# A change to a kernel

A Trainium2 kernel in Tile for eight cores. Each change is traced through the code before it is run; then its result is given, and at the end why.

## The inputs

From the reference program:

~~~python
kernel_name = 'mk_seq_postln_d1_jaxref_r4_90f761'
_drawn_inputs = setup_float32
def setup_float32(seed: int=0):
    np.random.seed(seed)
    _w = jnp.asarray
    def _L0_attn_setup():
        import jax, jax.numpy as jnp
        import numpy as np
        NUM_HEADS = 16
        ATT_WINDOW = 128
        GLOBAL_SIZE = 64
        key = jax.random.key(0)
        ks = jax.random.split(key, 10)
        B, S, HID = (1, 512, 256)
        w = lambda k: jax.random.normal(k, (HID, HID), jnp.float32) * 0.02
        b = lambda k: jax.random.normal(k, (HID,), jnp.float32) * 0.02
        return {'x': jax.random.normal(ks[0], (B, S, HID), jnp.float32), 'wq': w(ks[1]), 'bq': b(ks[2]), 'wk': w(ks[3]), 'bk': b(ks[4]), 'wv': w(ks[5]), 'bv': b(ks[6]), 'wo': w(ks[7]), 'bo': b(ks[8])}
    _L0_attn_in = _L0_attn_setup()
    def _L0_ffn_setup():
        import jax, jax.numpy as jnp
        import numpy as np
        B, T, D, E, H = (8, 512, 256, 8, 64)
        LN_EPS = 1e-05
        key = jax.random.key(0)
        ks = jax.random.split(key, 4)
        return {'x': jax.random.normal(ks[0], (B, T, D), dtype=jnp.float32), 'Wg': jax.random.normal(ks[1], (E, D), dtype=jnp.float32) * 0.02, 'ln_scale': jnp.ones((E, D), dtype=jnp.float32), 'ln_bias': jnp.zeros((E, D), dtype=jnp.float32), 'W1': jax.random.normal(ks[2], (E, D, H), dtype=jnp.float32) * 0.02, 'b1': jnp.zeros((E, H), dtype=jnp.float32), 'W2': jax.random.normal(ks[3], (E, H, D), dtype=jnp.float32) * 0.02, 'b2': jnp.zeros((E, D), dtype=jnp.float32)}
    _L0_ffn_in = _L0_ffn_setup()
    _d = {'L0_attn_x': _L0_attn_in['x'], 'L0_attn_wq': _L0_attn_in['wq'], 'L0_attn_bq': _L0_attn_in['bq'], 'L0_attn_wk': _L0_attn_in['wk'], 'L0_attn_bk': _L0_attn_in['bk'], 'L0_attn_wv': _L0_attn_in['wv'], 'L0_attn_bv': _L0_attn_in['bv'], 'L0_attn_wo': _L0_attn_in['wo'], 'L0_attn_bo': _L0_attn_in['bo'], 'L0_ffn_Wg': _L0_ffn_in['Wg'], 'L0_ffn_ln_scale': _L0_ffn_in['ln_scale'], 'L0_ffn_ln_bias': _L0_ffn_in['ln_bias'], 'L0_ffn_W1': _L0_ffn_in['W1'], 'L0_ffn_b1': _L0_ffn_in['b1'], 'L0_ffn_W2': _L0_ffn_in['W2'], 'L0_ffn_b2': _L0_ffn_in['b2']}
    _x0 = _d['L0_attn_x']
    _d['L0_attn_x'] = jax.random.normal(jax.random.fold_in(jax.random.key(0), 1), (2, 2048, 256), dtype=_x0.dtype)
    del _x0
    return _d
def setup_float32(seed=0):
    import zlib
    import numpy as np
    out = dict(_drawn_inputs(seed))
    spreads = {'L0_ffn_ln_scale': (1.0, 0.6),
     'L0_ffn_ln_bias': (0.0, 2.0),
     'L0_ffn_b1': (0.0, 0.8),
     'L0_ffn_b2': (0.0, 0.1)}
    factors = {'L0_attn_wq': 8.0,
     'L0_attn_bq': 8.0,
     'L0_attn_wk': 8.0,
     'L0_attn_bk': 40.745,
     'L0_attn_wv': 8.0,
     'L0_attn_bv': 4.929,
     'L0_attn_wo': 5.678,
     'L0_attn_bo': 5.328}
    for name, (base, spread) in spreads.items():
        noise = np.random.default_rng([zlib.crc32(name.encode()), seed]).standard_normal(out[name].shape)
        drawn = base * np.exp(spread * noise) if base else spread * noise
        out[name] = jnp.asarray(drawn.astype(out[name].dtype))
    for name, factor in factors.items():
        out[name] = (out[name] * factor).astype(out[name].dtype)
    return out
def setup_inputs():
    return {k: jnp.asarray(v).astype(jnp.bfloat16) for k, v in setup_float32(0).items()}
~~~

## The kernel

This version passes the check below. Lines that stand in the diff are not repeated here, as marked.

~~~python
from concourse import mybir, bass
from concourse.kernels.custom_comms.operand import get_peer_info
from concourse.libnrt import PhysicalAddress, logical_to_physical_core_id
BF = mybir.dt.bfloat16
F32 = mybir.dt.float32
ACT = mybir.ActivationFunctionType
OP = mybir.AluOpType
AX = mybir.AxisListType
ENG = mybir.EngineType
EPS = 1e-5
BIG = 1e30
def input_shard_spec():
    return {"L0_attn_x": ("core_a", ("core_b", "hbm"), None)}
def _peer(arm, rank):
    base = arm.logical - arm.logical % 8
    phys = logical_to_physical_core_id(base + rank, arm.node_id_4)
    return PhysicalAddress.from_phys(phys % 128, node_id=arm.node_id_4)
def _route(src, dst):
    i = get_peer_info(src, dst)
    return dict(pid=i.peer_pid, routing_id=i.peer_routing_id, dma_engine_mask=i.peer_dma_mask)
def _bits(src, dst):
    return bin(get_peer_info(src, dst).peer_dma_mask).count("1")
def kernel(tc, ins, outs):
    nc = tc.nc
    from contextlib import ExitStack
    with ExitStack() as es:
        sb = es.enter_context(tc.sbuf_pool(name="sb", bufs=1))
        work = es.enter_context(tc.sbuf_pool(name="work", bufs=4))
        psp = es.enter_context(tc.psum_pool(name="ps", bufs=8))
        gx = sb.tile([128, 4, 18], F32, name="gx")
        every = sb.tile([128, 8, 4, 256], BF, name="every")
        cc = es.enter_context(tc.collective(replica_groups=[list(range(8))], shared_outs=[gx[:], every[:]], sems=3))
        with tc.manual_schedule():
            _body(tc, nc, ins, outs, sb, work, psp, gx, every, cc)
def _body(tc, nc, ins, outs, sb, work, psp, gx, every, cc):
    out = outs[0]
    V, S, G, T = nc.vector, nc.scalar, nc.gpsimd, nc.tensor
    def bank(name, dt=F32):
        return psp.tile([128, 512 if dt == F32 else 1024], dt, name=name, tag="b")
    def st(name, shape, dt=BF):
        return sb.tile(shape, dt, name=name)
    g = {k[3:]: v[tuple(slice(None) for _ in v.shape)] for k, v in ins.items()}
# ... lines 43 to 61 stand in the diff
    dma(x_sb[:], x.rearrange("a (w p) f -> p (a w) f", p=128))
    for i, nm in enumerate(("attn_wk", "attn_wq")):
        dma(wsb[:, i], g[nm].rearrange("(o p) i -> p o i", p=128))
    for i, nm in enumerate(("attn_bk", "attn_bq")):
        dma(brows[4 * i : 4 * i + 4, :].rearrange("g (r s) -> g r s", s=32)[:, :, 0:16], g[nm].rearrange("(g r d) -> g r d", g=4, r=4))
    dma(brows[8:12, :], g["ffn_b1"].rearrange("(p e) h -> p (e h)", e=2))
# ... lines 68 to 126 stand in the diff
        n = 0
        for d in range(1, 4):
            t = (r // 4) * 4 + (r - d) % 4
            cc.remote_dma(gx[:, d, :], gx[:, 0, :], remote_sem=cc.sems[0], **_route(arm.pa, _peer(arm, t)))
# ... lines 131 to 168 stand in the diff
    eT = st("eT", [128, 4, 128])
    aT = st("aT", [128, 4, 2, 128])
# ... lines 171 to 179 stand in the diff
                T.matmul(sc[w][r][:, gg * 128 : gg * 128 + 128], lhsT=qT[q, gg, c], rhs=kT[q, gg, c], start=True, stop=True)
    def max_red(w):
# ... lines 182 to 236 stand in the diff
    for gg in range(4):
        T.matmul(pg3[:, gg], lhsT=qgx[:, gg].rearrange("p a b -> p (a b)"), rhs=kgA[:, gg], start=False, stop=True, skip_group_check=True)
    gmf = st("gmf", [64, 4], F32)
    V.tensor_reduce(out=gmf[:], in_=pg3, axis=AX.X, op=OP.max)
    V.scalar_tensor_tensor(out=gmx[:, :, 0:4], in0=gmf[:].unsqueeze(1).to_broadcast([64, 4, 4]), scalar=0.0, in1=r16[:].unsqueeze(2).to_broadcast([64, 4, 4]), op0=OP.max, op1=OP.mult)
    pgm = bank("pgm")
    T.matmul(pgm[:, 0:16], lhsT=gmx[:].rearrange("p a b -> p (a b)"), rhs=T16[:], start=True, stop=True)
# ... lines 244 to 271 stand in the diff
        for ih in range(2):
            T.matmul(o, lhsT=xsb[:, ih], rhs=wvT[:, ih].unsqueeze(1).to_broadcast([128, 2, 256]), start=ih == 0, stop=False)
        T.matmul(o, lhsT=tokr[:], rhs=bvr[:].unsqueeze(1).to_broadcast([1, 2, 256]), start=False, stop=False)
        T.matmul(p[:], lhsT=negones[:], rhs=pads(vp[:, 2 * h : 2 * h + 2].rearrange("p w a b -> p (w a) b")), start=False, stop=True)
# ... lines 276 to 284 stand in the diff
                T.matmul(t[r][:, gg * 128 : gg * 128 + 128], lhsT=kT[q, gg, c], rhs=qT[q, gg, c], start=True, stop=False, skip_group_check=True)
            for r in range(4):
                qq = slice(32 * r, 32 * r + 32)
                T.matmul(t[r][:, gg * 128 : gg * 128 + 128], lhsT=selm[qq, gg], rhs=mT[qq, w], start=False, stop=True, skip_group_check=True)
        pts[w] = []
        for r in range(4):
            pt = work.tile([128, 4, 128], BF, name="pt", bufs=12)
# ... lines 292 to 315 stand in the diff
            rows32 = slice(32 * j, 32 * j + 32)
# ... lines 317 to 324 stand in the diff
        T.matmul(a3[:, :, ::32], lhsT=ident[:], rhs=corr[:, w // 2, :, 4 * (w % 2) : 4 * (w % 2) + 4], start=False, stop=False, skip_group_check=True)
        for r in range(4):
            for den in range(2):
                for gg in range(4):
                    h = 4 * gg + r
                    j, hf = (h % 8) // 2, h // 8
                    rows32 = slice(32 * j, 32 * j + 32)
                    T.matmul(
                        a3[rows32, 2 * den + hf],
                        lhsT=onesp[:, h % 2].rearrange("p a b -> p (a b)") if den else vp[:, w, h // 2, (h % 2) * 32 : (h % 2) * 32 + 32],
                        rhs=pts[w][r][:, gg], start=False, stop=True, skip_group_check=True,
                    )
        rec = work.tile([128, 2, 256], F32, name="rec", bufs=2)
# ... lines 338 to 344 stand in the diff
    wog = st("wog", [128, 3, 2, 8])
# ... lines 346 to 409 stand in the diff
        k = 0
# ... lines 411 to 431 stand in the diff
            T.transpose(pt[:, hf * 128 : hf * 128 + 128], xh[:, w, hf * 128 : hf * 128 + 128], ident[:])
        V.tensor_copy(out=xhT[:, :, cols(w)], in_=pt[:, 0:256].rearrange("p (a t) -> p a t", a=2))
    lmx = st("lmx", [128, 2, 4], F32)
    msk = st("msk", [128, 4, 8], F32)
    mskb = st("mskb", [128, 4, 8])
    mskT = st("mskT", [8, 512])
    penT = st("penT", [8, 512])
    def gate(h):
        lg = plg[h][:, 0:16].rearrange("p (w e) -> p w e", w=2)
        ww = slice(2 * h, 2 * h + 2)
        V.tensor_reduce(out=lmx[:, 0, ww], in_=lg, axis=AX.X, op=OP.max)
        V.tensor_tensor(out=msk[:, ww], in0=lg, in1=lmx[:, 0, ww].unsqueeze(2).to_broadcast([128, 2, 8]), op=OP.is_ge)
        V.tensor_tensor(out=msk[:, ww], in0=msk[:, ww], in1=desc[:].unsqueeze(1).to_broadcast([128, 2, 8]), op=OP.mult)
        V.tensor_reduce(out=lmx[:, 1, ww], in_=msk[:, ww], axis=AX.X, op=OP.max)
        V.tensor_tensor(out=mskb[:, ww], in0=msk[:, ww], in1=lmx[:, 1, ww].unsqueeze(2).to_broadcast([128, 2, 8]), op=OP.is_equal)
        pmt = bank("pmt", BF)
        for w in (2 * h, 2 * h + 1):
# ... lines 449 to 455 stand in the diff
        for pp in range(4):
            p = bank("ph")
            T.matmul(p[:, 0:256], lhsT=selp[:, 2 * pp : 2 * pp + 2].rearrange("p e h -> p (e h)"), rhs=penT[:, c], start=True, stop=False)
            for ih in range(2):
                T.matmul(p[:, 0:256], lhsT=w1s[:, ih, 2 * pp : 2 * pp + 2].rearrange("p e h -> p (e h)"), rhs=xhT[:, ih, c], start=False, stop=ih == 1)
            S.activation(out=hT[:, pp, c], in_=p[:, 0:256], func=ACT.Gelu, bias=b1f[:, pp : pp + 1])
    def fin(w):
        p = bank("pz")
        T.matmul(p[:, 0:256], lhsT=ident[:], rhs=x1[:, w], start=True, stop=False)
        T.matmul(p[:, 0:256], lhsT=mskT[:, cols(w)], rhs=b2_sb[:], start=False, stop=False)
        for pp in range(4):
            T.matmul(p[:, 0:256], lhsT=hT[:, pp, cols(w)], rhs=w2_sb[:, pp], start=False, stop=pp == 3)
        V.bn_stats(out=stt[:, 1, w], in_=p[:, 0:256])
        V.bn_aggr(out=mv[:, 1, w], in_=stt[:, 1, w])
        V.tensor_scalar(out=ve2[:, w : w + 1], in0=mv[:, 1, w, 1:2], scalar1=EPS, scalar2=None, op0=OP.add)
        G.tensor_tensor(out=rs2[:, w : w + 1], in0=ve2[:, w : w + 1], in1=mhalf[:, 0:1], op=OP.pow)
        return p
    def yout(w, p):
        V.tensor_scalar(out=every[:, 0, w], in0=p[:, 0:256], scalar1=mv[:, 1, w, 0:1], scalar2=rs2[:, w : w + 1], op0=OP.subtract, op1=OP.mult)
    o = out.rearrange("b (c w p) f -> p (b c) w f", p=128, w=4)
    def send(h):
        for arm in tc.SwitchCoreId([ENG.Pool, ENG.SP], n=128):
            r = arm.logical % 8
            if r:
                cc.remote_dma(every[:, r, 2 * h : 2 * h + 2, :], every[:, 0, 2 * h : 2 * h + 2, :], remote_sem=cc.sems[1 + h], **_route(arm.pa, _peer(arm, 0)))
            else:
                nc.sync.dma_start(out=o[:, 0, 2 * h : 2 * h + 2], in_=every[:, 0, 2 * h : 2 * h + 2])
                n = sum(_bits(_peer(arm, s), arm.pa) for s in range(1, 8))
                cc.wait_inc(cc.sems[1 + h], n, acquire=[every[:, 1:, 2 * h : 2 * h + 2, :]])
                for w in (2 * h, 2 * h + 1):
                    nc.sync.dma_start(out=o[:, 1:, w, :], in_=every[:, 1:, w, :])
# ... lines 487 to 517 stand in the diff
    ffn(0)
    gate(1)
    xhtr(3)
    p0 = fin(0)
    p1 = fin(1)
    ffn(1)
    yout(0, p0)
    yout(1, p1)
    send(0)
    p2 = fin(2)
    p3 = fin(3)
    yout(2, p2)
    yout(3, p3)
    send(1)
~~~

## The check

Each version is built for the chip and then run in the instruction-level simulator with its race detector on. The run must end, and the outputs must be finite and agree with the reference within bounds. A version can fail by a data race, a semaphore race, a deadlock, NaN or inf, wrong values, a read of memory that it has not written, or a refusal by the build. The simulator fills memory that was never written with NaN and refuses most reads of bytes that still belong to an earlier tile. Tile gives a tile its slot at its first write; tiles of one tag take their slots in the order in which the code first writes them, while other ready work may be reordered; a deadlock over slots is found when the kernel is built.

## Change 1, to the kernel above

~~~diff
--- before.py
+++ after.py
@@ -43,19 +43,22 @@
     x = g["attn_x"]
     x_sb = st("x_sb", [128, 4, 256])
     wsb = st("wsb", [128, 4, 2, 256])
-    rows = st("rows", [25, 256])
+    rows = st("rows", [24, 256])
+    bor = st("bor", [2, 128])
     brows = st("brows", [12, 128])
     bvr = st("bvr", [1, 256])
     b2_sb = st("b2_sb", [8, 256])
     w1_sb = st("w1_sb", [128, 2, 8, 64])
     w2_sb = st("w2_sb", [128, 4, 256])
     ident = st("ident", [128, 128])
-    warm = st("warm", [128, 512])
+    warm = st("warm", [128, 256])
     wqk = st("wqk", [128, 2, 2, 16, 32])
+    ones = st("ones", [128, 128])
     V.memset(ident[:], 0.0)
     V.memset(warm[:], 0.0)
     V.memset(brows[:], 0.0)
     G.affine_select(out=ident[:], in_=ident[:], compare_op=OP.not_equal, fill=1.0, base=0, pattern=[[-1, 128]], channel_multiplier=1)
+    G.memset(wqk[:], 0.0)
     S.preload_act_table_set("natural_log_exp_and_others")
     def dma(o, i):
         nc.sync.dma_start(out=o, in_=i)
@@ -68,59 +71,86 @@
     dma(wsb[:, 2], g["attn_wv"].rearrange("(o p) i -> p o i", p=128))
     dma(bvr[:], g["attn_bv"].rearrange("(a f) -> a f", a=1))
     dma(wsb[:, 3], g["attn_wo"].rearrange("(o p) i -> p o i", p=128))
-    dma(rows[0:1, :], g["attn_bo"].rearrange("(a f) -> a f", a=1))
-    dma(rows[1:9, :], g["ffn_Wg"])
-    dma(rows[9:17, :], g["ffn_ln_scale"])
-    dma(rows[17:25, :], g["ffn_ln_bias"])
+    dma(bor[:], g["attn_bo"].rearrange("(a f) -> a f", a=2))
+    dma(rows[0:8, :], g["ffn_Wg"])
+    dma(rows[8:16, :], g["ffn_ln_scale"])
+    dma(rows[16:24, :], g["ffn_ln_bias"])
     for dh in range(2):
         dma(w1_sb[:, dh], g["ffn_W1"][:, dh * 128 : dh * 128 + 128, :].rearrange("e d h -> d e h"))
     dma(w2_sb[:], g["ffn_W2"].rearrange("(p e) h d -> (e h) p d", e=2))
     dma(b2_sb[:], g["ffn_b2"])
+    def filler(t, n):
+        for _ in range(n):
+            T.matmul(t[:, 0:256], lhsT=warm[:, 0:128], rhs=warm[:], start=True, stop=True, skip_group_check=True)
+    px = [bank("px", BF) for _ in range(2)]
     pwarm = bank("pwarm")
-    for _ in range(6):
-        T.matmul(pwarm[:], lhsT=warm[:, 0:128], rhs=warm[:], start=True, stop=True)
-    V.memset(wqk[:], 0.0)
-    ones = st("ones", [128, 128])
+    filler(pwarm, 11)
     V.memset(ones[:], 1.0)
-    tokr = st("tokr", [1, 128])
-    V.memset(tokr[:], 2048.0)
-    negones = st("negones", [128, 128])
-    V.memset(negones[:], -1.0)
-    onesp = st("onesp", [128, 2, 2, 16])
-    V.memset(onesp[:], 0.0)
-    V.memset(onesp[:, 0, 0, :], 1.0)
-    V.memset(onesp[:, 1, 1, :], 1.0)
-    navg = st("navg", [128, 128])
-    V.memset(navg[:], -1.0 / 256)
-    mhalf = st("mhalf", [128, 2], F32)
-    V.memset(mhalf[:], -0.5)
-    mpad = st("mpad", [128, 4, 4, 32])
-    V.memset(mpad[:], 0.0)
-    vp = st("vp", [128, 4, 8, 64])
-    V.memset(vp[:], 0.0)
-    vg = st("vg", [80, 8, 64])
-    V.memset(vg[:], 0.0)
+    sel4 = st("sel4", [128, 4])
+    m4 = st("m4", [128, 4])
+    r16 = st("r16", [64, 4])
+    T16 = st("T16", [64, 16])
+    sel16 = st("sel16", [128, 4, 4])
+    with nc.allow_low_precision("sums of zeros and ones"):
+        V.tensor_reduce(out=sel4[:], in_=ident[:].rearrange("p (r s) -> p s r", r=4)[:, 0:4], axis=AX.X, op=OP.add)
+        V.tensor_copy(out=sel16[:], in_=ident[:].rearrange("p (r s) -> p s r", r=4)[:, 0:4])
+        V.tensor_reduce(out=m4[:], in_=ident[:].rearrange("p (r s) -> p r s", r=4), axis=AX.X, op=OP.add)
+        V.tensor_reduce(out=r16[:], in_=ident[0:64, 0:64].rearrange("p (r s) -> p r s", r=4), axis=AX.X, op=OP.add, negate=True)
+        V.tensor_reduce(out=T16[:], in_=ident[0:64, 0:64].rearrange("p (r t) -> p t r", r=4), axis=AX.X, op=OP.add)
+    selm = st("selm", [128, 4, 128])
+    bd = st("bd", [128, 16, 16])
+    bden = st("bden", [128, 256])
+    selp = st("selp", [8, 8, 64])
+    S.activation(out=selm[:], in_=sel4[:].unsqueeze(2).to_broadcast([128, 4, 128]), func=ACT.Copy)
+    S.activation(out=bd[:], in_=sel16[:].rearrange("p g r -> p (g r)").unsqueeze(2).to_broadcast([128, 16, 16]), func=ACT.Copy)
+    S.activation(out=bden[:].rearrange("p (a b) -> p a b", a=16), in_=sel16[:].rearrange("p g r -> p (g r)").unsqueeze(2).to_broadcast([128, 16, 16]), func=ACT.Copy, scale=1920.0)
+    S.activation(out=selp[:], in_=ident[0:8, 0:8].unsqueeze(2).to_broadcast([8, 8, 64]), func=ACT.Copy, scale=BIG)
+    C = st("C", [128, 2, 2, 128])
+    V.memset(C[:], -1.0 / 256)
+    for i in range(2):
+        V.tensor_tensor(out=C[:, i, i], in0=C[:, i, i], in1=ident[:], op=OP.add)
+    L = st("L", [4, 16, 16])
+    R = st("R", [4, 80])
+    V.memset(R[:], 0.0)
+    V.tensor_copy(out=L[:].rearrange("p a (w i) -> p a w i", w=4), in_=ident[0:4, 0:4].unsqueeze(1).unsqueeze(3).to_broadcast([4, 16, 4, 4]))
+    V.tensor_scalar(out=R[:, 0:16].rearrange("p (w i) -> p w i", w=4), in0=ident[0:4, 0:4].unsqueeze(2).to_broadcast([4, 4, 4]), scalar1=-BIG, scalar2=None, op0=OP.mult)
+    V.tensor_scalar(out=R[:, 64:80].rearrange("p (w i) -> p w i", w=4), in0=ident[0:4, 0:4].unsqueeze(2).to_broadcast([4, 4, 4]), scalar1=-1.0, scalar2=BIG, op0=OP.add, op1=OP.mult)
     gmx = st("gmx", [64, 4, 32])
     V.memset(gmx[:], 0.0)
+    mpad = st("mpad", [128, 4, 4, 32])
+    G.memset(mpad[:], 0.0)
+    vp = st("vp", [128, 4, 8, 64])
+    G.memset(vp[:], 0.0)
+    vg = st("vg", [80, 8, 64])
+    G.memset(vg[:], 0.0)
     kgB = st("kgB", [128, 4, 80], F32)
-    V.memset(kgB[:, :, 0:64], 0.0)
-    R = st("R", [4, 80])
-    V.memset(R[:], 0.0)
-    desc = st("desc", [128, 8], F32)
-    for e in range(8):
-        V.memset(desc[:, e : e + 1], float(8 - e))
+    G.memset(kgB[:, :, 0:64], 0.0)
     xT = st("xT", [128, 2, 512])
-    px = bank("px", BF)
     for hf in range(2):
         for w in range(4):
-            T.transpose(px[:, hf * 512 + w * 128 : hf * 512 + w * 128 + 128], x_sb[:, w, hf * 128 : hf * 128 + 128], ident[:])
-    S.activation(out=xT[:, 0], in_=px[:, 0:512], func=ACT.Copy)
-    V.tensor_copy(out=gx[:, 0, 0:16].bitcast(BF).rearrange("p (a b) -> p a b", a=2), in_=px[:].rearrange("p (a b) -> p a b", a=2)[:, :, ::32])
-    V.tensor_copy(out=xT[:, 1], in_=px[:, 512:1024])
+            T.transpose(px[hf][:, w * 128 : w * 128 + 128], x_sb[:, w, hf * 128 : hf * 128 + 128], ident[:])
     pcs = bank("pcs")
     for hf in range(2):
         for w in range(4):
             T.matmul(pcs[:, hf : hf + 1], lhsT=x_sb[:, w, hf * 128 : hf * 128 + 128], rhs=ones[:, 0:1], start=w == 0, stop=w == 3)
+    S.activation(out=xT[:, 0], in_=px[0][:, 0:512], func=ACT.Copy)
+    V.tensor_copy(out=xT[:, 1], in_=px[1][:, 0:512])
+    def wtr(i):
+        p = bank("pw", BF)
+        for oh in range(2):
+            for ih in range(2):
+                c = ih * 256 + oh * 128
+                T.transpose(p[:, c : c + 128], wsb[:, i, oh, ih * 128 : ih * 128 + 128], ident[:])
+        return p
+    pw = [wtr(0), wtr(1)]
+    pr = bank("pr", BF)
+    T.transpose(pr[:, 64:76], brows[:], ident[0:12, 0:12])
+    V.tensor_copy(out=wqk[:, 0].rearrange("p i h d -> p (i h) d")[:, :, 0:16], in_=pw[0][:, 0:512].rearrange("p (h d) -> p h d", d=16))
+    S.activation(out=wqk[:, 1].rearrange("p i h d -> p (i h) d")[:, :, 0:16], in_=pw[1][:, 0:512].rearrange("p (h d) -> p h d", d=16), func=ACT.Copy)
+    bT = st("bT", [128, 12], F32)
+    V.tensor_copy(out=bT[:], in_=pr[:, 64:76])
+    V.tensor_scalar(out=bT[:, 4:8], in0=pr[:, 68:72], scalar1=0.25, scalar2=None, op0=OP.mult)
+    V.tensor_copy(out=gx[:, 0, 0:16].bitcast(BF).rearrange("p (a b) -> p a b", a=2), in_=xT[:, :, ::32])
     V.tensor_copy(out=gx[:, 0, 16:18], in_=pcs[:, 0:2])
     for arm in tc.SwitchCoreId([ENG.Pool], n=128):
         r = arm.logical % 8
@@ -131,38 +161,27 @@
             s = (r // 4) * 4 + (r + d) % 4
             n += _bits(_peer(arm, s), arm.pa)
         cc.wait_inc(cc.sems[0], n, acquire=[gx[:, 1:4, :]])
-    def wtr(pair):
-        pw = bank("pw", BF)
-        for k in range(2):
-            for oh in range(2):
-                for ih in range(2):
-                    c = k * 512 + ih * 256 + oh * 128
-                    T.transpose(pw[:, c : c + 128], wsb[:, pair * 2 + k, oh, ih * 128 : ih * 128 + 128], ident[:])
-        return pw
-    pw = wtr(0)
-    V.tensor_copy(out=wqk[:, 0].rearrange("p i h d -> p (i h) d")[:, :, 0:16], in_=pw[:, 0:512].rearrange("p (h d) -> p h d", d=16))
-    S.activation(out=wqk[:, 1].rearrange("p i h d -> p (i h) d")[:, :, 0:16], in_=pw[:, 512:1024].rearrange("p (h d) -> p h d", d=16), func=ACT.Copy)
-    pr = bank("pr", BF)
-    T.transpose(pr[:, 64:76], brows[:], ident[0:12, 0:12])
-    bT = st("bT", [128, 12], F32)
-    V.tensor_copy(out=bT[:], in_=pr[:, 64:76])
-    V.tensor_scalar(out=bT[:, 4:8], in0=pr[:, 68:72], scalar1=0.25, scalar2=None, op0=OP.mult)
     qT = st("qT", [128, 4, 512], F32)
     kT = st("kT", [128, 4, 512], F32)
     def wl(k, ih, gg):
         return wqk[:, k, ih, 4 * gg : 4 * gg + 4, :].rearrange("p h d -> p (h d)")
     def proj(hh, dve):
         c = slice(256 * hh, 256 * hh + 256)
-        for gg in range(4):
-            p = bank("pqk")
+        for gp in range(2):
             for k in range(2):
-                for ih in range(2):
-                    T.matmul(p[:, k * 256 : k * 256 + 256], lhsT=wl(k, ih, gg), rhs=xT[:, ih, c], start=ih == 0, stop=ih == 1)
-            if dve:
-                V.tensor_scalar(out=kT[:, gg, c], in0=p[:, 0:256], scalar1=bT[:, gg : gg + 1], scalar2=None, op0=OP.add)
-            else:
-                S.activation(out=kT[:, gg, c], in_=p[:, 0:256], func=ACT.Identity, bias=bT[:, gg : gg + 1])
-            S.activation(out=qT[:, gg, c], in_=p[:, 256:512], func=ACT.Identity, scale=0.25, bias=bT[:, 4 + gg : 5 + gg])
+                p = bank("pqk")
+                for gg in (2 * gp, 2 * gp + 1):
+                    o = p[:, (gg % 2) * 256 : (gg % 2) * 256 + 256]
+                    for ih in range(2):
+                        T.matmul(o, lhsT=wl(k, ih, gg), rhs=xT[:, ih, c], start=ih == 0, stop=ih == 1)
+                for gg in (2 * gp, 2 * gp + 1):
+                    o = p[:, (gg % 2) * 256 : (gg % 2) * 256 + 256]
+                    if k == 1:
+                        S.activation(out=qT[:, gg, c], in_=o, func=ACT.Identity, scale=0.25, bias=bT[:, 4 + gg : 5 + gg])
+                    elif dve:
+                        V.tensor_scalar(out=kT[:, gg, c], in0=o, scalar1=bT[:, gg : gg + 1], scalar2=None, op0=OP.add)
+                    else:
+                        S.activation(out=kT[:, gg, c], in_=o, func=ACT.Identity, bias=bT[:, gg : gg + 1])
     proj(0, True)
     mx = st("mx", [128, 4, 16], F32)
     mT = st("mT", [128, 4, 128])
@@ -171,9 +190,10 @@
     sc = {}
     def cols(w):
         return slice(w * 128, w * 128 + 128)
-    def max_mm(w):
+    def max_mm(w, fill=0):
         c = cols(w)
         sc[w] = [bank("psc") for _ in range(4)]
+        filler(sc[w][0], fill)
         for gg in range(4):
             for r in range(4):
                 q = slice(32 * r, 32 * r + 16)
@@ -182,55 +202,42 @@
         for r in range(4):
             V.tensor_reduce(out=mx[:, w, 4 * r : 4 * r + 4], in_=sc[w][r][:].rearrange("p (g k) -> p g k", g=4), axis=AX.X, op=OP.max)
         V.tensor_scalar(out=mpad[:, w, :, 0:4], in0=mx[:, w].rearrange("p (r g) -> p r g", r=4), scalar1=-1.0, scalar2=0.0, op0=OP.mult, op1=OP.min)
-    def max_fin(w):
+    def max_fin(w, fill=0):
         pm = bank("pm")
+        filler(pm, fill)
         T.matmul(pm[:, 0:128], lhsT=mpad[:, w].rearrange("p r g -> p (r g)"), rhs=ident[:], start=True, stop=True)
         V.tensor_copy(out=mT[:, w], in_=pm[:, 0:128])
         V.tensor_tensor(out=mT[:, w, ::32], in0=pm[:, 0:128:32], in1=gmT[:, 4 * w : 4 * w + 4], op=OP.min)
         S.activation(out=eT[:, w], in_=mT[:, w], func=ACT.Exp)
     max_mm(0)
+    proj(1, False)
     max_red(0)
-    proj(1, False)
-    sel4 = st("sel4", [128, 4])
-    m4 = st("m4", [128, 4])
-    r16 = st("r16", [64, 4])
-    T16 = st("T16", [64, 16])
-    L = st("L", [4, 16, 16])
-    sel16 = st("sel16", [128, 4, 4])
-    selm = st("selm", [128, 4, 128])
-    bd = st("bd", [128, 16, 16])
-    bden = st("bden", [128, 256])
-    selp = st("selp", [8, 8, 64])
-    with nc.allow_low_precision("sums of zeros and ones"):
-        V.tensor_reduce(out=m4[:], in_=ident[:].rearrange("p (r s) -> p r s", r=4), axis=AX.X, op=OP.add)
-        V.tensor_reduce(out=r16[:], in_=ident[0:64, 0:64].rearrange("p (r s) -> p r s", r=4), axis=AX.X, op=OP.add, negate=True)
-        V.tensor_reduce(out=T16[:], in_=ident[0:64, 0:64].rearrange("p (r t) -> p t r", r=4), axis=AX.X, op=OP.add)
-        V.tensor_reduce(out=sel4[:], in_=ident[:].rearrange("p (r s) -> p s r", r=4)[:, 0:4], axis=AX.X, op=OP.add)
-    G.tensor_copy(out=sel16[:], in_=ident[:].rearrange("p (r s) -> p s r", r=4)[:, 0:4])
-    G.tensor_copy(out=L[:].rearrange("p a (w i) -> p a w i", w=4), in_=ident[0:4, 0:4].unsqueeze(1).unsqueeze(3).to_broadcast([4, 16, 4, 4]))
-    G.tensor_scalar(out=R[:, 0:16].rearrange("p (w i) -> p w i", w=4), in0=ident[0:4, 0:4].unsqueeze(2).to_broadcast([4, 4, 4]), scalar1=-BIG, scalar2=None, op0=OP.mult)
-    G.tensor_scalar(out=R[:, 64:80].rearrange("p (w i) -> p w i", w=4), in0=ident[0:4, 0:4].unsqueeze(2).to_broadcast([4, 4, 4]), scalar1=-1.0, scalar2=BIG, op0=OP.add, op1=OP.mult)
-    G.tensor_copy(out=bd[:], in_=sel16[:].rearrange("p g r -> p (g r)").unsqueeze(2).to_broadcast([128, 16, 16]))
-    G.tensor_scalar(out=bden[:].rearrange("p (a b) -> p a b", a=16), in0=bd[:], scalar1=1920.0, scalar2=None, op0=OP.mult)
-    G.tensor_copy(out=selm[:], in_=sel4[:].unsqueeze(2).to_broadcast([128, 4, 128]))
-    pw = wtr(1)
-    wvo = st("wvo", [128, 2, 2, 256])
-    S.activation(out=wvo[:, 0].rearrange("p b c -> p (b c)"), in_=pw[:, 0:512], func=ACT.Copy)
-    S.activation(out=wvo[:, 1].rearrange("p b c -> p (b c)"), in_=pw[:, 512:1024], func=ACT.Copy)
-    wvT, woT = wvo[:, 0], wvo[:, 1]
     def pads(t):
         return t.rearrange("p a (b c) -> p a b c", c=16)[:, :, ::3, :]
+    pwv = wtr(2)
+    wvT = st("wvT", [128, 2, 256])
+    V.tensor_copy(out=wvT[:].rearrange("p b c -> p (b c)"), in_=pwv[:, 0:512])
     qgx = st("qgx", [128, 4, 4, 16], F32)
-    for gg in range(4):
-        G.tensor_tensor(out=qgx[:, gg], in0=qT[:, gg, ::32].unsqueeze(1).to_broadcast([128, 4, 16]), in1=m4[:].unsqueeze(2).to_broadcast([128, 4, 16]), op=OP.mult)
     kgA = st("kgA", [128, 4, 80], F32)
     pk = bank("pkg")
     for gg in range(4):
         for ih in range(2):
             T.matmul(pk[:, gg * 64 : gg * 64 + 64], lhsT=wl(0, ih, gg), rhs=gx[:, :, ih * 8 : ih * 8 + 8].bitcast(BF), start=ih == 0, stop=ih == 1)
     V.tensor_tensor(out=kgA[:, :, 0:64], in0=pk[:, 0:256].rearrange("p (g t) -> p g t", g=4), in1=bT[:, 0:4].unsqueeze(2).to_broadcast([128, 4, 64]), op=OP.add)
+    V.tensor_scalar(out=kgA[:, :, 64:80], in0=kgA[:, :, 0:16], scalar1=2.0, scalar2=None, op0=OP.mult)
+    V.tensor_tensor(out=qgx[:], in0=qT[:, :, ::32].unsqueeze(2).to_broadcast([128, 4, 4, 16]), in1=m4[:].unsqueeze(1).unsqueeze(3).to_broadcast([128, 4, 4, 16]), op=OP.mult)
     G.tensor_copy(out=kgB[:, :, 64:80], in_=kgA[:, :, 0:16])
-    G.tensor_scalar(out=kgA[:, :, 64:80], in0=kgA[:, :, 0:16], scalar1=2.0, scalar2=None, op0=OP.mult)
+    xga = st("xga", [128, 2, 80])
+    G.tensor_copy(out=xga[:, :, 0:64].rearrange("p a (s t) -> p a s t", s=4), in_=gx[:, :, 0:16].bitcast(BF).rearrange("p s (a t) -> p a s t", a=2))
+    G.tensor_copy(out=xga[:, :, 64:80], in_=xga[:, :, 0:16])
+    for w2 in range(2):
+        p = bank("pv")
+        for w in (2 * w2, 2 * w2 + 1):
+            o = p[:, (w % 2) * 256 : (w % 2) * 256 + 256]
+            for ih in range(2):
+                T.matmul(o, lhsT=xT[:, ih, cols(w)], rhs=wvT[:, ih], start=ih == 0, stop=False)
+            T.matmul(o, lhsT=ones[0:1, :], rhs=bvr[:], start=False, stop=True)
+        S.activation(out=pads(vp[:, 2 * w2 : 2 * w2 + 2].rearrange("p w a b -> p (w a) b")), in_=p[:].rearrange("p (a b c) -> p a b c", b=2, c=16), func=ACT.Copy)
     pg = bank("pgs")
     pg3 = pg[0:64, 0:320].rearrange("p (g k) -> p g k", g=4)
     T.matmul(pg3, lhsT=L[:, 0:4].rearrange("p a b -> p (a b)"), rhs=R[:].unsqueeze(1).to_broadcast([4, 4, 80]), start=True, stop=False, skip_group_check=True)
@@ -244,28 +251,34 @@
     gmT = st("gmT", [128, 16], F32)
     V.tensor_copy(out=gmT[:], in_=pgm[:, 0:16])
     max_fin(0)
-    for w2 in range(2):
-        p = bank("pv")
-        for w in (2 * w2, 2 * w2 + 1):
-            o = p[:, (w % 2) * 256 : (w % 2) * 256 + 256]
-            for ih in range(2):
-                T.matmul(o, lhsT=xT[:, ih, cols(w)], rhs=wvT[:, ih], start=ih == 0, stop=False)
-            T.matmul(o, lhsT=ones[0:1, :], rhs=bvr[:], start=False, stop=True)
-        S.activation(out=pads(vp[:, 2 * w2 : 2 * w2 + 2].rearrange("p w a b -> p (w a) b")), in_=p[:].rearrange("p (a b c) -> p a b c", b=2, c=16), func=ACT.Copy)
-    xga = st("xga", [128, 2, 80])
-    G.tensor_copy(out=xga[:, :, 0:64].rearrange("p a (s t) -> p a s t", s=4), in_=gx[:, :, 0:16].bitcast(BF).rearrange("p s (a t) -> p a s t", a=2))
-    G.tensor_copy(out=xga[:, :, 64:80], in_=xga[:, :, 0:16])
     xs = st("xs", [128, 2], F32)
     V.tensor_reduce(out=xs[:], in_=gx[:, :, 16:18].rearrange("p s a -> p a s"), axis=AX.X, op=OP.add)
     xsb = st("xsb", [128, 2, 128])
-    G.tensor_copy(out=xsb[:], in_=xs[:].unsqueeze(2).to_broadcast([128, 2, 128]))
-    pvg = bank("pvg")
-    for ih in range(2):
-        T.matmul(pvg[0:80, 0:256], lhsT=xga[:, ih], rhs=wvT[:, ih], start=ih == 0, stop=False)
-    T.matmul(pvg[0:80, 0:256], lhsT=ones[0:1, 0:80], rhs=bvr[:], start=False, stop=True)
-    S.activation(out=pads(vg[:]), in_=pvg[0:80, 0:256].rearrange("p (a b c) -> p a b c", b=2, c=16), func=ACT.Copy)
+    V.tensor_copy(out=xsb[:], in_=xs[:].unsqueeze(2).to_broadcast([128, 2, 128]))
+    def vglob():
+        pvg = bank("pvg")
+        for ih in range(2):
+            T.matmul(pvg[0:80, 0:256], lhsT=xga[:, ih], rhs=wvT[:, ih], start=ih == 0, stop=False)
+        T.matmul(pvg[0:80, 0:256], lhsT=ones[0:1, 0:80], rhs=bvr[:], start=False, stop=True)
+        S.activation(out=pads(vg[:]), in_=pvg[0:80, 0:256].rearrange("p (a b c) -> p a b c", b=2, c=16), func=ACT.Copy)
     ur = st("ur", [128, 4, 256])
     u = st("u", [128, 4, 256])
+    tokr = st("tokr", [1, 128])
+    G.memset(tokr[:], 2048.0)
+    negones = st("negones", [128, 128])
+    G.memset(negones[:], -1.0)
+    onesp = st("onesp", [128, 2, 2, 16])
+    G.memset(onesp[:], 0.0)
+    G.memset(onesp[:, 0, 0, :], 1.0)
+    G.memset(onesp[:, 1, 1, :], 1.0)
+    mhalf = st("mhalf", [128, 2], F32)
+    G.memset(mhalf[:], -0.5)
+    epsv = st("epsv", [128, 2], F32)
+    G.memset(epsv[:, 0:1], EPS * EPS / (1 + EPS))
+    G.memset(epsv[:, 1:2], EPS)
+    desc = st("desc", [128, 8], F32)
+    for e in range(8):
+        G.memset(desc[:, e : e + 1], float(8 - e))
     def usum(h):
         p = bank("pu")
         o = p[:].rearrange("p (a b) -> p a b", a=2)
@@ -276,9 +289,10 @@
         S.activation(out=ur[:, 2 * h : 2 * h + 2].rearrange("p a b -> p (a b)"), in_=p[:], func=ACT.Copy)
         G.tensor_tensor(out=u[:, 2 * h : 2 * h + 2], in0=ur[:, 2 * h : 2 * h + 2], in1=bd[:].rearrange("p a b -> p (a b)").unsqueeze(1).to_broadcast([128, 2, 256]), op=OP.mult)
     pts = {}
-    def st_exp(w):
+    def st_exp(w, fill=0):
         c = cols(w)
         t = [bank("pst") for _ in range(4)]
+        filler(t[0], fill)
         for gg in range(4):
             for r in range(4):
                 q = slice(32 * r, 32 * r + 16)
@@ -292,24 +306,29 @@
             S.activation(out=pt[:].rearrange("p g q -> p (g q)"), in_=t[r][:], func=ACT.Exp)
             pts[w].append(pt)
     corr = st("corr", [128, 2, 4, 8])
-    def gcorr(h):
-        mg = work.tile([128, 16, 8], BF, name="mg", bufs=2)
-        for w in (2 * h, 2 * h + 1):
-            G.tensor_tensor(
-                out=mg[:, :, 4 * (w % 2) : 4 * (w % 2) + 4], in0=mT[:, w, ::32].unsqueeze(1).to_broadcast([128, 16, 4]),
-                in1=sel16[:].rearrange("p g r -> p (g r)").unsqueeze(2).to_broadcast([128, 16, 4]), op=OP.mult,
-            )
-        p = bank("pgt")
-        o = p[0:80, 0:256].rearrange("p (a b) -> p a b", a=2)
-        T.matmul(o, lhsT=ones[:, 0:80], rhs=mg[:].rearrange("p a b -> p (a b)").unsqueeze(1).to_broadcast([128, 2, 128]), start=True, stop=False, skip_group_check=True)
+    gc = {}
+    def g_raw():
+        p = gc["p"] = bank("pgt")
+        o = gc["o"] = p[0:80, :].rearrange("p (k a t) -> p k a t", k=2, a=16)
         for k in range(2):
-            T.matmul(o[:, k].rearrange("p (a b) -> p a b", a=16), lhsT=R[:], rhs=L[:, :, 8 * h : 8 * h + 8], start=False, stop=False, skip_group_check=True)
+            T.matmul(o[:, k], lhsT=R[:], rhs=L[:], start=k == 0, stop=False, skip_group_check=True)
             for gg in range(4):
-                T.matmul(o[:, k, gg * 32 : gg * 32 + 32].rearrange("p (a b) -> p a b", a=4), lhsT=(kgA, kgB)[k][:, gg], rhs=qgx[:, gg, :, 8 * h : 8 * h + 8], start=False, stop=True, skip_group_check=True)
-        pe = work.tile([80, 2, 128], F32, name="pe", bufs=2)
-        S.activation(out=pe[:], in_=o, func=ACT.Exp)
-        ge = work.tile([80, 16, 8], BF, name="ge", bufs=2)
-        G.tensor_tensor(out=ge[:].rearrange("p a b -> p (a b)"), in0=pe[:, 0], in1=pe[:, 1], op=OP.subtract)
+                T.matmul(o[:, k, 4 * gg : 4 * gg + 4], lhsT=(kgA, kgB)[k][:, gg], rhs=qgx[:, gg], start=False, stop=True, skip_group_check=True)
+    def g_exp(h):
+        mg = work.tile([128, 16, 2, 4], BF, name="mg", bufs=2)
+        V.tensor_tensor(
+            out=mg[:], in0=mT[:, 2 * h : 2 * h + 2, ::32].unsqueeze(1).to_broadcast([128, 16, 2, 4]),
+            in1=sel16[:].rearrange("p g r -> p (g r)").unsqueeze(2).unsqueeze(3).to_broadcast([128, 16, 2, 4]), op=OP.mult,
+        )
+        oh = gc["o"][:, :, :, 8 * h : 8 * h + 8]
+        for k in range(2):
+            T.matmul(oh[:, k], lhsT=ones[:, 0:80], rhs=mg[:].rearrange("p a b c -> p a (b c)"), start=False, stop=True, skip_group_check=True)
+        pe = work.tile([80, 2, 16, 8], F32, name="pe", bufs=2)
+        S.activation(out=pe[:], in_=oh, func=ACT.Exp)
+        ge = gc[h] = work.tile([80, 16, 8], BF, name="ge", bufs=2)
+        V.tensor_tensor(out=ge[:], in0=pe[:, 0], in1=pe[:, 1], op=OP.subtract)
+    def g_corr(h):
+        ge = gc[h]
         pc = bank("pc")
         for hd in range(16):
             j, hf = (hd % 8) // 2, hd // 8
@@ -317,8 +336,9 @@
             T.matmul(pc[rows32, hf * 8 : hf * 8 + 8], lhsT=vg[:, hd // 2, (hd % 2) * 32 : (hd % 2) * 32 + 32], rhs=ge[:, hd], start=(hd % 2 == 0 and hf == 0), stop=True, skip_group_check=True)
             T.matmul(pc[rows32, 16 + hf * 8 : 24 + hf * 8], lhsT=onesp[0:80, hd % 2].rearrange("p a b -> p (a b)"), rhs=ge[:, hd], start=False, stop=True, skip_group_check=True)
         V.tensor_copy(out=corr[:, h].rearrange("p a b -> p (a b)"), in_=pc[:, 0:32])
-    def pv(w):
+    def pv(w, fill=0):
         av = bank("av")
+        filler(av, fill)
         a3 = av[:].rearrange("p (a q) -> p a q", a=4)
         for i in range(4):
             T.matmul(a3[:, i], lhsT=(u[:, w] if i < 2 else bden[:])[:, (i % 2) * 128 : (i % 2) * 128 + 128], rhs=eT[:, w], start=i == 0, stop=False, skip_group_check=True)
@@ -338,7 +358,7 @@
         S.activation(out=rec[:, 0], in_=av[:, 256:512], func=ACT.Ln)
         S.activation(out=rec[:, 1], in_=rec[:, 0], func=ACT.Exp, scale=-1.0)
         V.tensor_tensor(out=aT[:, w].rearrange("p a q -> p (a q)"), in0=av[:, 0:256], in1=rec[:, 1], op=OP.mult)
-    rT = st("rT", [128, 2, 25])
+    rT = st("rT", [128, 2, 26])
     wgf = st("wgf", [128, 2, 8], F32)
     wgh = st("wgh", [128, 2, 2, 8])
     wogf = st("wogf", [128, 3, 8], F32)
@@ -346,64 +366,77 @@
     w1s = st("w1s", [128, 2, 8, 64])
     lns = st("lns", [128, 2, 8], F32)
     b1f = st("b1f", [128, 4], F32)
-    cen = st("cen", [128, 128])
-    def ffn_prep():
-        G.tensor_tensor(out=cen[:], in0=ident[:], in1=navg[:], op=OP.add)
-        G.tensor_scalar(out=selp[:], in0=ident[0:8, 0:8].unsqueeze(2).to_broadcast([8, 8, 64]), scalar1=BIG, scalar2=None, op0=OP.mult)
+    woc = st("woc", [128, 2, 256])
+    boc = st("boc", [1, 256])
+    V.memset(wogf[:], 0.0)
+    def crow(i):
+        return C[:, i].rearrange("p a b -> p (a b)")
+    def ffn_prep1():
         pr2 = bank("pr2", BF)
         for hf in range(2):
-            T.transpose(pr2[:, hf * 32 : hf * 32 + 25], rows[0:25, hf * 128 : hf * 128 + 128], ident[0:25, 0:25])
-        S.activation(out=rT[:], in_=pr2[:, 0:64].rearrange("p (a b) -> p a b", a=2)[:, :, 0:25], func=ACT.Copy)
+            T.transpose(pr2[:, hf * 32 : hf * 32 + 24], rows[0:24, hf * 128 : hf * 128 + 128], ident[0:24, 0:24])
+        T.transpose(pr2[:, 64:66], bor[:], ident[0:2, 0:2])
+        V.tensor_copy(out=rT[:, :, 0:24], in_=pr2[:, 0:64].rearrange("p (a b) -> p a b", a=2)[:, :, 0:24])
+        V.tensor_copy(out=rT[:, :, 24:25], in_=pr2[:, 64:66].unsqueeze(2))
+        G.tensor_scalar(out=lns[:], in0=rT[:, :, 8:16], scalar1=(1 + EPS) ** -0.5, scalar2=None, op0=OP.mult)
+        for ih in range(2):
+            G.tensor_tensor(out=w1s[:, ih], in0=w1_sb[:, ih], in1=lns[:, ih].unsqueeze(2).to_broadcast([128, 8, 64]), op=OP.mult)
         pmn = bank("pmn")
         for oh in range(2):
             for ih in range(2):
-                T.matmul(pmn[:, oh * 8 : oh * 8 + 8], lhsT=(cen if oh == ih else navg)[:], rhs=rT[:, ih, 1:9], start=ih == 0, stop=ih == 1)
-        S.activation(out=wgf[:], in_=pmn[:, 0:16].rearrange("p (a b) -> p a b", a=2), func=ACT.Copy)
-        G.tensor_copy(out=wgh[:, :, 0], in_=wgf[:])
-        G.tensor_tensor(out=wgh[:, :, 1], in0=wgf[:], in1=wgh[:, :, 0], op=OP.subtract)
-        G.tensor_scalar(out=lns[:], in0=rT[:, :, 9:17], scalar1=(1 + EPS) ** -0.5, scalar2=None, op0=OP.mult)
+                T.matmul(pmn[:, oh * 8 : oh * 8 + 8], lhsT=C[:, ih, oh], rhs=rT[:, ih, 0:8], start=ih == 0, stop=ih == 1)
+        V.tensor_copy(out=wgf[:], in_=pmn[:, 0:16].rearrange("p (a b) -> p a b", a=2))
+        V.tensor_copy(out=wgh[:, :, 0], in_=wgf[:])
+        V.tensor_tensor(out=wgh[:, :, 1], in0=wgf[:], in1=wgh[:, :, 0], op=OP.subtract)
+        pwo = bank("pwo")
+        for ch in range(2):
+            for oh in range(2):
+                T.matmul(pwo[:, ch * 256 : ch * 256 + 256], lhsT=wsb[:, 3, oh, ch * 128 : ch * 128 + 128], rhs=crow(oh), start=oh == 0, stop=oh == 1)
+        S.activation(out=woc[:].rearrange("p a b -> p (a b)"), in_=pwo[:], func=ACT.Copy)
+    def ffn_prep2():
         pb = bank("pb")
+        for oh in range(2):
+            T.matmul(pb[0:1, 128:384], lhsT=rT[:, oh, 24:25], rhs=crow(oh), start=oh == 0, stop=oh == 1)
         for pp in range(4):
             for ih in range(2):
-                T.matmul(pb[:, 2 * pp : 2 * pp + 2], lhsT=w1_sb[:, ih, 2 * pp : 2 * pp + 2].rearrange("p e h -> p (e h)"), rhs=rT[:, ih, 17 + 2 * pp : 19 + 2 * pp], start=ih == 0, stop=ih == 1)
-        for e in range(2):
-            q = slice(64 * e, 64 * e + 64)
-            V.tensor_tensor(out=b1f[q], in0=pb[q, e:8:2], in1=bT[q, 8:12], op=OP.add)
-        for ih in range(2):
-            G.tensor_tensor(out=w1s[:, ih], in0=w1_sb[:, ih], in1=lns[:, ih].unsqueeze(2).to_broadcast([128, 8, 64]), op=OP.mult)
-        pwo = bank("pwo")
+                T.matmul(pb[:, 2 * pp : 2 * pp + 2], lhsT=w1_sb[:, ih, 2 * pp : 2 * pp + 2].rearrange("p e h -> p (e h)"), rhs=rT[:, ih, 16 + 2 * pp : 18 + 2 * pp], start=ih == 0, stop=ih == 1)
         for hf in range(3):
             k = 0
             for oh in range(2):
                 for hl in range(2):
                     if hf < 2:
-                        T.matmul(pwo[:, hf * 8 : hf * 8 + 8], lhsT=wsb[:, 3, oh, hf * 128 : hf * 128 + 128], rhs=wgh[:, oh, hl], start=k == 0, stop=k == 3)
+                        T.matmul(pb[:, 16 + hf * 8 : 24 + hf * 8], lhsT=wsb[:, 3, oh, hf * 128 : hf * 128 + 128], rhs=wgh[:, oh, hl], start=k == 0, stop=k == 3)
                     else:
-                        T.matmul(pwo[0:1, 16:24], lhsT=rT[:, oh, 0:1], rhs=wgh[:, oh, hl], start=k == 0, stop=k == 3)
+                        T.matmul(pb[0:1, 32:40], lhsT=rT[:, oh, 24:25], rhs=wgh[:, oh, hl], start=k == 0, stop=k == 3)
                     k += 1
-        V.memset(wogf[:], 0.0)
-        S.activation(out=wogf[:, 0:2], in_=pwo[:, 0:16].rearrange("p (a b) -> p a b", a=2), func=ACT.Copy)
-        S.activation(out=wogf[0:1, 2], in_=pwo[0:1, 16:24], func=ACT.Copy)
+        S.activation(out=wogf[:, 0:2], in_=pb[:, 16:32].rearrange("p (a b) -> p a b", a=2), func=ACT.Copy)
+        S.activation(out=wogf[0:1, 2], in_=pb[0:1, 32:40], func=ACT.Copy)
+        S.activation(out=boc[:], in_=pb[0:1, 128:384], func=ACT.Copy)
+        for e in range(2):
+            q = slice(64 * e, 64 * e + 64)
+            V.tensor_tensor(out=b1f[q], in0=pb[q, e:8:2], in1=bT[q, 8:12], op=OP.add)
         G.tensor_copy(out=wog[:, :, 0], in_=wogf[:])
         G.tensor_tensor(out=wog[:, :, 1], in0=wogf[:], in1=wog[:, :, 0], op=OP.subtract)
     stt = st("stt", [128, 2, 4, 6], F32)
     mv = st("mv", [128, 2, 4, 2], F32)
-    ve = st("ve", [128, 4, 2], F32)
     lv = st("lv", [128, 4, 2], F32)
     rs = st("rs", [128, 4, 2], F32)
     ve2 = st("ve2", [128, 4], F32)
     rs2 = st("rs2", [128, 4], F32)
-    nm = st("nm", [128, 4], F32)
     x1 = st("x1", [128, 4, 256])
     xh = st("xh", [128, 4, 256])
     xhT = st("xhT", [128, 2, 512])
     plg = {}
-    def post1(w):
+    ss = st("ss", [128, 4], F32)
+    junk = st("junk", [128, 256])
+    def post1(w, fill=0):
         p = bank("pxp")
-        T.matmul(p[:, 0:256], lhsT=ident[:], rhs=x_sb[:, w], start=True, stop=False)
-        T.matmul(p[:, 0:256], lhsT=ones[0:1, :], rhs=rows[0:1, :], start=False, stop=False)
+        filler(p, fill)
         for hf in range(2):
-            T.matmul(p[:, 0:256], lhsT=aT[:, w, hf], rhs=woT[:, hf], start=False, stop=hf == 1)
+            T.matmul(p[:, 0:256], lhsT=xT[:, hf, cols(w)], rhs=crow(hf), start=hf == 0, stop=False)
+        T.matmul(p[:, 0:256], lhsT=ones[0:1, :], rhs=boc[:], start=False, stop=False)
+        for hf in range(2):
+            T.matmul(p[:, 0:256], lhsT=aT[:, w, hf], rhs=woc[:, hf], start=False, stop=hf == 1)
         if w % 2 == 0:
             plg[w // 2] = bank("plg")
         o = plg[w // 2][:, (w % 2) * 8 : (w % 2) * 8 + 8]
@@ -411,21 +444,18 @@
         for hf in range(2):
             for hl in range(2):
                 T.matmul(o, lhsT=xT[:, hf, cols(w)], rhs=wgh[:, hf, hl], start=k == 0, stop=False)
-                T.matmul(o, lhsT=aT[:, w, hf], rhs=wog[:, hf, hl], start=False, stop=False)
                 k += 1
         for hl in range(2):
-            T.matmul(o, lhsT=ones[0:1, :], rhs=wog[0:1, 2, hl], start=False, stop=hl == 1)
-        V.bn_stats(out=stt[:, 0, w], in_=p[:, 0:256])
-        V.bn_aggr(out=mv[:, 0, w], in_=stt[:, 0, w])
-        v = mv[:, 0, w, 1:2]
-        V.tensor_scalar(out=ve[:, w, 0:1], in0=v, scalar1=EPS * EPS / (1 + EPS), scalar2=None, op0=OP.add)
-        V.tensor_scalar(out=ve[:, w, 1:2], in0=v, scalar1=EPS, scalar2=None, op0=OP.add)
-        S.activation(out=lv[:, w], in_=ve[:, w], func=ACT.Ln)
-        V.tensor_tensor(out=lv[:, w, 1:2], in0=lv[:, w, 1:2], in1=lv[:, w, 0:1], op=OP.subtract)
+            T.matmul(o, lhsT=ones[0:1, :], rhs=wog[0:1, 2, hl], start=False, stop=False)
+        for hf in range(2):
+            for hl in range(2):
+                T.matmul(o, lhsT=aT[:, w, hf], rhs=wog[:, hf, hl], start=False, stop=hf == 1 and hl == 1)
+        S.activation(out=junk[:], in_=p[:, 0:256], func=ACT.Square, accum_out=ss[:, w : w + 1])
+        for i in range(2):
+            S.activation(out=lv[:, w, i : i + 1], in_=ss[:, w : w + 1], func=ACT.Ln, scale=1.0 / 256, bias=epsv[:, i : i + 1])
         S.activation(out=rs[:, w], in_=lv[:, w], func=ACT.Exp, scale=-0.5)
-        V.tensor_scalar(out=nm[:, w : w + 1], in0=mv[:, 0, w, 0:1], scalar1=rs[:, w, 0:1], scalar2=-1.0, op0=OP.mult, op1=OP.mult)
-        S.activation(out=xh[:, w], in_=p[:, 0:256], func=ACT.Identity, scale=rs[:, w, 0:1], bias=nm[:, w : w + 1])
-        G.tensor_scalar(out=x1[:, w], in0=xh[:, w], scalar1=rs[:, w, 1:2], scalar2=None, op0=OP.mult)
+        S.activation(out=xh[:, w], in_=p[:, 0:256], func=ACT.Copy, scale=rs[:, w, 0:1])
+        V.tensor_scalar(out=x1[:, w], in0=p[:, 0:256], scalar1=rs[:, w, 1:2], scalar2=None, op0=OP.mult)
     def xhtr(w):
         pt = bank("pxt", BF)
         for hf in range(2):
@@ -449,7 +479,7 @@
             T.transpose(pmt[0:8, (w % 2) * 128 : (w % 2) * 128 + 128], mskb[:, w], ident[:])
         c = slice(256 * h, 256 * h + 256)
         V.tensor_copy(out=mskT[:, c], in_=pmt[0:8, 0:256])
-        G.tensor_scalar(out=penT[:, c], in0=mskT[:, c], scalar1=-1.0, scalar2=None, op0=OP.add)
+        V.tensor_scalar(out=penT[:, c], in0=mskT[:, c], scalar1=-1.0, scalar2=None, op0=OP.add)
     hT = st("hT", [128, 4, 512])
     def ffn(h):
         c = slice(256 * h, 256 * h + 256)
@@ -487,31 +517,36 @@
     max_mm(1)
     st_exp(0)
     max_red(1)
+    g_raw()
+    vglob()
     usum(0)
     max_fin(1)
-    gcorr(0)
     max_mm(2)
+    g_exp(0)
+    max_red(2)
+    st_exp(1)
+    g_corr(0)
     pv(0)
-    st_exp(1)
-    max_red(2)
-    ffn_prep()
+    ffn_prep1()
     max_fin(2)
+    max_mm(3)
+    max_red(3)
+    st_exp(2)
     pv(1)
-    max_mm(3)
-    st_exp(2)
+    ffn_prep2()
+    usum(1)
     post1(0)
-    max_red(3)
-    usum(1)
     max_fin(3)
-    gcorr(1)
+    g_exp(1)
+    st_exp(3)
+    xhtr(0)
     post1(1)
-    xhtr(0)
-    st_exp(3)
+    g_corr(1)
     pv(2)
     gate(0)
     xhtr(1)
+    pv(3)
     post1(2)
-    pv(3)
     xhtr(2)
     post1(3)
     S.preload_act_table(ACT.Gelu)
~~~

### Trace

1. Hunks in order.
- Setup: `rows` shrinks to 24 rows, `bor` [2,128] appears, `warm` halves, `ones` is allocated earlier, and the `wqk` memset goes to Pool.
- Loads and prologue: row indices drop by one, `filler` appears, `px` becomes two PSUM tiles, the selector constants move up (DVE/ACT), `C` replaces `cen`/`navg`, several memsets go to Pool, and `wtr` takes one weight.
- `gx[:, 0, 0:16]` is now copied from `xT`. Semaphores are untouched.
- `proj`: one bank per (gp, k).
- `max_mm`, `max_fin`, `st_exp`, `pv`, `post1`: a `fill` argument.
- Globals: `qgx` in one DVE op; `pv` banks and `xga` move earlier; `vglob` becomes a function; `epsv` is new.
- `gcorr` splits into `g_raw`/`g_exp`/`g_corr`, with one `pgt` bank held across both halves.
- `ffn_prep` splits; `woc` and `boc` are new; `post1` uses centred weights and a Square sum.
- `penT` goes to DVE; the final call order changes.

2. Filler. No call passes `fill`, so only `filler(pwarm, 11)` emits matmuls: `warm[:, 0:128]` against [128,256] into `pwarm[:, 0:256]`. `V.memset(warm[:], 0.0)` writes those bytes first. Nothing reads `pwarm`. Closed.

3. Slots, tag "b", 8 buffers. Can a new bank need a slot whose last access comes later in the code?
- Prologue: pwarm, px0, px1, pcs, pw0, pw1, pr make seven, first written in that order.
- max_mm(0) leaves 4 psc open across proj(1), whose pqk banks each close within their own trip. At most 5 are open.
- max_mm(1) leaves 4 psc, and st_exp(0) opens 4 pst: 8 exactly, with no `pgt` yet, since `g_raw()` follows `max_red(1)`.
- Afterwards `pgt` is open: max_mm(2) gives 5, max_red(2) brings it to 1, st_exp(1) gives 5, pc and av give 2 each, max_mm(3) gives 5, st_exp(2) gives 5.
- post1(0) opens plg[0]: `pgt`, `plg`, `pxp` make 3. g_exp(1) closes `pgt`; st_exp(3) gives 4+1.
- End: p0 and p1 open plus one `ph`.
The count never exceeds 8, so no cycle arises. For "pt", bufs=12: twelve tiles after st_exp(2), and st_exp(3) reuses those of window 0, whose reader pv(0) stands earlier.

4. `pgt` accumulation. View k=2, a=16, t=16 is 512 fp32, one bank. For k=0, `rhs=L[:]` writes [80,16,16] with start=True and clears the bits of the bank over three quadrants. Four kgA products then add on rows 4gg..4gg+3. For k=1, start=False: columns 256–511 have clear bits, so the R product overwrites and kgB adds. The Trainium skill's PSUM page gives exactly this idiom. g_exp(0) adds `mg` on t 0..7 where bits are set; g_exp(1) adds on t 8..15. No other `first_mm` touches that bank while it is open. The PE write of half 1 follows the ACT read of half 0 by Tile's bank tracking. Index check: old `qgx[:, gg, :, 8h:8h+8]` landed on a=4gg+r, as here. Masked entries are near -1e30, so exp gives 0; adding `mg` last changes only rounding.

5. `g_exp` operands. `mg` [128,16,2,4] has three free dims in every operand; flattened (w,i) equals the old 4*(w%2)+i. `mT` for windows 2h, 2h+1 comes from max_fin(0),(1) before g_exp(0), and max_fin(2),(3) before g_exp(1). `pe` and `ge` are SBUF. `vg` is filled by `vglob()` before g_corr(0), and each `corr` half precedes its pv calls.

6. Constants. `C` is -1/256 plus ident on the diagonal blocks: 255/256 fits bf16 exactly. `R` is memset, then columns 0:16 and 64:80 are written, all before `g_raw`. `bd` and `bden` come from `sel16`, `selm` from `sel4`, each written on DVE above its ACT reader. `selp` is ident scaled by 1e30. `tokr`, `negones`, `onesp`, `mhalf`, `desc`, `epsv` are memset on Pool before the calls using them. Pool touches no PSUM operand anywhere in the new lines.

7. Transposed rows. `rows[0:24]` gives rT columns 0:8 Wg, 8:16 scale, 16:24 bias; the readers use `0:8`, `8:16`, `16 + 2 * pp`. `bor` transposes into pr2[:, 64:66], two even bf16 columns on a 4-byte boundary, and goes to rT[:, a, 24] as bo[128a+p]. Column 25 is never written; is it read? Readers stop at `24:25`. Closed.

8. Packed `pb`. Columns 128:384 on partition 0 are finished before `pb[:, 0:2]` starts. Each later start clears bits, not data, and each group ends before the next begins. The reads 16:32, 32:40, 128:384 and `e:8:2` match the writes. `wogf` is memset before its ACT writes.

9. `woc`. `wsb[p,3,oh,i]` is wo[oh*128+p, i]; as lhsT against `crow(oh)` it yields sum over o of wo[o,i]C[o,c]: wo transposed, centred on its output columns. `xT` against `crow(hf)` gives centred x, and `boc` gives centred bo. So `p` has mean near zero, up to bf16 rounding of `woc`. Gate logits still use the high/low split `wgh`/`wog`, so expert choice is not coarsened.

10. Statistics. Square with `accum_out` sums 256 values; Ln uses scale 1/256 and `epsv`; Exp with -0.5 yields rs0=(v+eps²/(1+eps))^-½ and rs1=(v+eps)^-½. Earlier x1 was xh times the ratio; now it is p·rs1, which is equal. Question: does `accum_out` start from zero on unwritten `ss`? The Trainium skill's activation-table page says results are added along the free dim into the engine's accumulator, which the output then carries; it does not spell out the reset. `ss` itself is never an input operand. Some risk remains. Copy with a [128,1] scale is an ordinary pointer operand; Square is among the functions listed.

11. Removed names. `ve`, `nm`, `cen`, `navg`, `woT` and `wvo` have no remaining reader: `fin` uses `ve2` and `mv[:, 1]`, and `usum` uses `wvT[:, ih]`, now a tile of the same shape.

12. Exchange of `gx`. `xT[:, :, ::32]` is [128,2,16], matching the bitcast view. Pool's earlier memsets need nothing from the peers, and each core's sends stand before its `wait_inc`. Counts and routes are unchanged.

13. `proj`: k=0 goes to kT with bT[gg], k=1 to qT with scale 0.25 and the pre-scaled bias. The second gg's start clears bits only after the first group has stopped. `qgx` [128,4,4,16] has three free dims; the values are as before.

14. Weighing. No fault was followed to a failure. The riskiest new access is the accumulation by `g_exp` into the long-held `pgt`, closed by `start=k == 0` in `g_raw` with no later start in that bank. The next risks are `accum_out` on `ss` and the bf16 rounding of `woc`. The forecast is a pass.

Verdict before the run: it passes the check (chance of passing: 82 in 100).

### Result

The version passed the check.

## Why change 1 passed

A near version deadlocked:

~~~text
concourse.bass_interp.DeadlockException: Deadlock detected!
Tile pst_1084 (needed by I-1088, InstMatmult from kernel.py::299) is waiting for a slot of tag 'b' of pool 'ps' (bufs=8); all of that tag's slots are held by pgt_1025, psc_1053, psc_1054, psc_1055, psc_1056, pst_1081, pst_1082, pst_1083.
If the tiles on a line above must be live at the same time, raise bufs= for their tag or give some of them another tag.
Core 0, ins I-1089, InstMatmult from kernel.py::302 deadlocked waiting for instruction I-1088, InstMatmult from kernel.py::299 to start in instruction I-1089
[cut]
~~~

From that version to this one:

~~~diff
--- before.py
+++ after.py
@@ -524,15 +524,15 @@
     max_mm(2)
     g_exp(0)
+    max_red(2)
     st_exp(1)
     g_corr(0)
-    max_red(2)
     pv(0)
     ffn_prep1()
     max_fin(2)
     max_mm(3)
+    max_red(3)
     st_exp(2)
     pv(1)
     ffn_prep2()
-    max_red(3)
     usum(1)
     post1(0)
~~~

The decisive rule is `psp` with `bufs=8` under tag "b", where a tile takes its slot at its first write and keeps it until its last access. `g_raw()` opens `pgt`, whose last reader is the Exp in `g_exp(1)`, so seven slots remain for everything between. `max_mm(2)` fills four `psc` and `st_exp(1)` needs four `pst`. In the passing order `max_red(2)` stands between them and frees the `psc`: 1 + 4 = 5. `max_red(3)` does the same before `st_exp(2)`.

The near version put `max_red(2)` after `g_corr(0)`. The message names just that set: `pgt_1025`, four `psc`, three `pst`, with `pst_1084` waiting, nine tiles for eight slots. The three `pst` cannot leave: each is filled over all four `gg` before its Exp, and the fourth is first written already at `gg` 0. The `psc` wait for `max_red(2)`, which likely sits on the Vector queue behind the `corr` copy of `g_corr(0)`, itself fed by matmuls behind `st_exp(1)`. The near order of `max_red(3)` after `st_exp(2)` gives the same nine; not run on its own. `max_mm(1)` with `st_exp(0)` reaches eight safely because `g_raw()` comes later.

On a chip. No chip run of this version is shown, and a pass in the simulator leaves that open.

The trace in hindsight. The forecast was right. Step 3 decided it: its counts, recounted, hold (seven in the prologue, eight at `st_exp(0)`, five at `st_exp(1)`, `st_exp(2)` and `st_exp(3)`), and it credits `max_red(2)` with bringing the count to 1. Step 14 named the `pgt` accumulation as the riskiest access, though the slots that `pgt` takes away were the narrower margin. One sentence of step 10 is false as written: `ss` is an input operand, since both Ln activations of `post1` read `in_=ss[:, w : w + 1]`. It is only no input of the Square that writes it, and that Square stands before them. The forecast does not turn on that sentence. Step 10 left open whether `accum_out` resets, resting on no printed line; the run settles that for the simulator only, as it does the bf16 rounding of `woc` within the check's bounds.

To carry over. When a change keeps one PSUM tile open across several phases that share its tag, recount the live tiles at every later point where two four-bank groups could meet, and check that the first group's last reader stands before the second group's first write.
